# A change to a kernel

A Trainium2 kernel in raw Bass. Each change is traced through the code before it is run; then its result is given, and at the end why.

## The inputs

From the reference program:

~~~python
kernel_name = 'mk_vit_tower_cls_d1_tok_img2048_r4_5ffa75'
~~~

The reference program's inputs, by name, type and shape:

~~~text
x: float32 [8, 256, 64, 2]
cls_tok: float32 [1, 1, 512]
L0_tok_log_dt: float32 [256]
L0_tok_B_ri: float32 [256, 64, 2]
L0_tok_inv_A_real: float32 [256, 64]
L0_tok_A_imag: float32 [256, 64]
L0_attn_c_attn_w: float32 [576, 512]
L0_attn_c_attn_b: float32 [576]
L0_attn_c_proj_w: float32 [512, 512]
L0_attn_c_proj_b: float32 [512]
L0_ffn_router_w: float32 [32, 512]
L0_ffn_expert_bias: float32 [32]
L0_ffn_gate_w: float32 [32, 256, 512]
L0_ffn_up_w: float32 [32, 256, 512]
L0_ffn_down_w: float32 [32, 512, 256]
L0_ffn_shared_gate_w: float32 [256, 512]
L0_ffn_shared_up_w: float32 [256, 512]
L0_ffn_shared_down_w: float32 [512, 256]
~~~

## The kernel

This version passes the check below. Parts that the changes do not touch are left out, as marked.

~~~python
from contextlib import ExitStack
import numpy as np
import concourse.bass as bass
from concourse import mybir
NCH = 8
SEQ = 512
DM = 512
HD = 32
EPS = 1e-5
NEXP = 32
FF = 256
ALPHA = 7.0
NT = 17
TOKENS = 128 * (NT - 1) + NCH
SLOTS = TOKENS * 4 // 128 + NEXP
NS = SLOTS + 6
# ... lines 17 to 22 stand in the diff
    LN2_HI = 0.693359375
    LN2_LO = float(np.log(2.0)) - LN2_HI
    done(V.tensor_scalar(t, x, -88.0, 89.0, ALU.max, ALU.min))
    done(V.tensor_scalar(k, t, float(1 / np.log(2.0)), ROUND, ALU.mult, ALU.add))
    done(V.tensor_scalar(k, k, ROUND, None, ALU.subtract))
    done(V.scalar_tensor_tensor(out=t, in0=k, scalar=-LN2_HI, in1=t, op0=ALU.mult, op1=ALU.add))
    done(V.scalar_tensor_tensor(out=t, in0=k, scalar=-LN2_LO, in1=t, op0=ALU.mult, op1=ALU.add))
    done(V.tensor_scalar(scale, k, 127.0, None, ALU.add))
    done(V.tensor_scalar(scale, scale, 23, None, ALU.logical_shift_left))
    fact = [1.0]
    for n in range(1, 8):
        fact.append(fact[-1] * n)
    done(V.tensor_scalar(k, t, 1 / fact[7], None, ALU.mult))
    for n in range(6, 0, -1):
        done(V.scalar_tensor_tensor(out=k, in0=k, scalar=1 / fact[n], in1=t, op0=ALU.add, op1=ALU.mult))
    done(V.scalar_tensor_tensor(out=out, in0=k, scalar=1.0, in1=scale.bitcast(mybir.dt.float32), op0=ALU.add, op1=ALU.mult))
def ssm_stage(nc, T, H, at, preload):
    f32 = mybir.dt.float32
    ALU = mybir.AluOpType
    NI = 128
    IC = 16
    CHUNKS = NI // IC
# ... lines 45 to 49 left out
    KC = DM // 128
    CLS = NT - 1
    ACT = mybir.ActivationFunctionType
    with ExitStack() as ctx:
        sb = lambda name, shape, dt=f32: ctx.enter_context(nc.sbuf_tensor(name, shape, dt))
        sem = lambda name: ctx.enter_context(nc.semaphore(name))
# ... lines 56 to 68 stand in the diff
        half = 2 * NI * NCH
        tv = prod[:, 0:half].rearrange("q (r s i b) -> q r s i b", r=2, s=2, b=LB // 2)
        tq = prod[:, half:2 * half].rearrange("q (r i c a) -> q r i c a", r=2, i=2 * IC, c=NCH)
        zq = sb("ssm_zq", [128, 3, 2, CHUNKS, 2 * IC])
        kb = [cri[:, n, :].rearrange("q (i b) -> q i b", b=LB) for n in range(2)]
        cst = sb("cls_stats", [128, 10])
        cx = wk[:, 0:4, :].rearrange("q k d -> q (k d)")
        cT = wk[:, 4:8, :]
        cv = wk[:, 8, :]
        ctp = ctx.enter_context(nc.psum_tensor("cls_tp", [128, 512], f32))
        cqk = ctx.enter_context(nc.psum_tensor("cls_qk", [128, 512], f32))
        ps = [ctx.enter_context(nc.psum_tensor(f"ssm_ps{n}", [128, IC, LB], f32)) for n in range(2)]
# ... lines 81 to 92 left out
        block = ctx.enter_context(nc.Block())
        @block.sync
        def _(sp):
            sp.dma_start(par[:, 1:, :], T["ssm_par"]).then_inc(in_ready, 16)
            for p in range(2):
                sp.dma_start(par[64 * p:64 * p + 64, 0, :],
# ... lines 99 to 102 left out
            rows = T["hs"].rearrange("i q b -> q i b")
            hs = T["hs"].rearrange("i (p c a) b -> p i c (a b)", p=2, c=NCH)
            tiles = H[:, 0:2 * NCH, :].rearrange("i (c p) l -> i p c l", p=2)
            def load_rows(ch):
                sp.wait_ge(k_stored[ch % 2], 16 * (ch // 2 + 1))
                i0 = ch * IC
                for p in range(2):
                    sp.dma_start(tiles[ch:NI:CHUNKS, p], hs[p, i0:i0 + IC]).then_inc(h_loaded, 16)
            for ch in range(CHUNKS):
                sp.wait_ge(prod_taken, ch + 1)
                sp.dma_start(rows[:, ch * IC:(ch + 1) * IC, :], kb[ch % 2]).then_inc(k_stored[ch % 2], 16)
# ... lines 114 to 117 left out
        def _(act):
# ... lines 119 to 139 left out
            for b in range(2):
                for j in range(4):
                    rows = slice(32 * j, 32 * j + 32)
                    nc.scalar.activation(at["kz"][rows, b, j, 0:1], cqk[rows, 0:1], ACT.Identity, bias=bias[rows, 4:5])
# ... lines 144 to 155 left out
        def _(dve):
            V = nc.vector
            steps = [0]
            def done(ins):
                steps[0] += 1
                ins.then_inc(dve_step, 1)
                dve.wait_ge(dve_step, steps[0])
            w = lambda k: wk[:, k, :]
            V.memset(at["r2"][:], 0.0)
            V.memset(at["kT"][:, :, 1 + 2 * 128:], 0.0)
# ... lines 166 to 172 stand in the diff
            V.tensor_scalar(w(2), w(0), -1.0, 1.0, ALU.mult, ALU.add)
            V.tensor_tensor(w(3), w(0), w(0), ALU.mult)
            done(V.tensor_tensor(w(4), w(1), w(1), ALU.mult))
            V.tensor_tensor(w(5), w(2), w(2), ALU.mult)
# ... lines 177 to 185 left out
            V.tensor_tensor(w(3), par[:, 3, :], w(2), ALU.mult)
            V.tensor_tensor(w(4), par[:, 4, :], w(1), ALU.mult)
            V.tensor_tensor(w(5), par[:, 3, :], w(1), ALU.mult)
            done(V.tensor_tensor(w(6), par[:, 4, :], w(2), ALU.mult))
# ... lines 190 to 198 left out
            cls = H[:, CLS, :]
# ... lines 200 to 207 left out
            for r in range(2):
                gg = ng[:, r, :].unsqueeze(1).unsqueeze(3).to_broadcast([128, 2, NI, NCH])
# ... lines 210 to 220 left out
            for k in range(1, 3):
                m = 1 << k
                old = v0[:, :, :, 1:m]
                for r in range(2):
                    zz = z[:, k, r, :].unsqueeze(1).unsqueeze(3).to_broadcast([128, 2, NI, m - 1])
# ... lines 226 to 230 left out
            for ch in range(CHUNKS):
# ... lines 232 to 236 left out
                for k in range(3):
# ... lines 238 to 246 left out
                    re, im = slice(0, IC), slice(IC, 2 * IC)
# ... lines 248 to 263 left out
        def _(pe):
            ident, watt, wo = at["ident"], at["watt"], at["wo"]
            pe.wait_ge(cls_xn, 1)
            for kc in range(KC):
                last = nc.tensor.transpose(ctp[:, kc * 128:(kc + 1) * 128], cx[:, kc * 128:(kc + 1) * 128], ident[:])
# ... lines 269 to 276 left out
            nc.tensor.transpose(ctp[:, 0:128], cv, ident[:]).then_inc(cls_pe, 1)
# ... lines 278 to 280 left out
            for ch in range(CHUNKS):
# ... lines 282 to 285 left out
                for i in range(IC):
                    for p in range(2):
                        h = slice(64 * p, 64 * p + 64)
# ... lines 289 to 293 left out
        def _(pool):
            pool.wait_ge(preloaded, 16 * len(preload))
            nc.gpsimd.tensor_scalar(at["battn"][:, 0:4], at["battn"][:, 0:4], float(HD) ** -0.5, None, ALU.mult).then_inc(bias_scaled, 1)
# ... lines 297 to 300 left out
def attention_inputs(nc, ctx, T, H):
    shapes = {
        "watt": [128, DM // 128, 6 * 128], "wo": [128, DM // 128, DM], "battn": [128, 6], "bo": [128, DM],
        "ident": [128, 128], "mask": [128, 1 + 2 * 128],
# ... lines 305 to 308 left out
    tiles = {n: ctx.enter_context(nc.sbuf_tensor("at_" + n, s, mybir.dt.float32)) for n, s in shapes.items()}
    loads = [(t[:], T[n].partition_broadcast(128) if n == "bo" else T[n]) for n, t in tiles.items()]
    f32, fr = mybir.dt.float32, mybir.dt.float32r
    made = {
        "power": ([128, 1], f32),
        "wh": ([128, DM // 128, 6 * 128], fr), "wl": ([128, DM // 128, 6 * 128], fr),
        "oh": ([128, DM // 128, DM], fr), "ol": ([128, DM // 128, DM], fr),
        "kz": ([128, 2, 4, 1 + 128], f32), "kT": ([128, 2, 2 + 2 * 128], f32), "r2": ([128, 2, 128], f32),
    }
    tiles.update({n: ctx.enter_context(nc.sbuf_tensor("at_" + n, s, dt)) for n, (s, dt) in made.items()})
    return tiles, loads + [(H[:, NT - 1, :], T["cls"].partition_broadcast(128))]
def attention_stage(nc, T, H, inputs):
    f32, bf16, fr = mybir.dt.float32, mybir.dt.bfloat16, mybir.dt.float32r
    ALU, ACT, AX = mybir.AluOpType, mybir.ActivationFunctionType, mybir.AxisListType
    KC = DM // 128
# ... lines 324 to 327 left out
    NK = 1 + 2 * 128
    CLS = 2 * NCH
    SCALE = float(HD) ** -0.5
# ... lines 331 to 353 left out
    with ExitStack() as ctx:
        sb = lambda name, shape, dt=f32: ctx.enter_context(nc.sbuf_tensor("at_" + name, shape, dt))
        pb = lambda name, shape, dt=f32: ctx.enter_context(nc.psum_tensor("at_" + name, shape, dt))
        sem = lambda name: ctx.enter_context(nc.semaphore("at_" + name))
        bias, bo, ident, selh, selv, quad = (inputs[n] for n in ("battn", "bo", "ident", "selh", "selv", "quad"))
# ... lines 359 to 365 left out
        xn = sb("xn", [128, 2, DM])
# ... lines 367 to 381 left out
        S = [pb(f"S{m}", [128, 512]) for m in range(4)]
# ... lines 383 to 399 left out
        turn, dve_turn, pool_turn = sem("turn"), sem("dve_turn"), sem("pool_turn")
# ... lines 401 to 403 left out
        with nc.Block() as block:
            @block.tensor
            def _(pe):
                with pe.Fori(0, ITERS) as it:
                    def project_in(b):
                        for p in range(2):
# ... lines 410 to 412 left out
                            for kc in range(KC):
                                last = nc.tensor.transpose(tp[bank][:, kc * 128:(kc + 1) * 128],
                                                           xn[:, p, kc * 128:(kc + 1) * 128], ident[:])
# ... lines 416 to 432 left out
                        for p in range(2):
                            last = nc.tensor.transpose(tp[bank][:, 128 * p:128 * p + 128],
                                                       vT[:, 128 * p:128 * p + 128], ident[:])
# ... lines 436 to 452 left out
                    def transpose_probs(g):
                        n, j = divmod(g, 4)
                        pe.wait_ge(exp_done, it * (4 * GROUPS) + 4 * g + 12)
                        for kc in range(1 + n % 2):
                            bank, uses = transposed(it, ("p", g, kc))
                            pe.wait_ge(tp_free[bank], uses)
                            for m in range(4):
                                last = nc.tensor.transpose(tp[bank][:, m * 128:(m + 1) * 128],
                                                           pg[:, g % 2, m, 1 + 128 * kc:129 + 128 * kc], ident[:])
# ... lines 462 to 464 left out
                    def context(n):
# ... lines 466 to 471 left out
                        nc.tensor.transpose(tp[bank][:, 0:128], r2[:, n % 2, :], ident[:]).then_inc(tp_full[bank], 1)
# ... lines 473 to 517 left out
            def _(act):
# ... lines 519 to 521 left out
                with act.Fori(0, ITERS) as it:
                    def evacuate(use, dst, view):
                        bank, uses = transposed(it, use)
                        if bank == 0:
                            act.wait_ge(tp_full[0], uses)
                            A.copy(dst, view(tp[0])).then_inc(tp_free[0], 1)
                    def project_in(b):
# ... lines 529 to 533 left out
                        for m in range(6):
# ... lines 535 to 538 left out
                            if m == 4:
                                for j in range(4):
                                    rows = slice(32 * j, 32 * j + 32)
                                    A.activation(kz[rows, b % 2, j, 1:], banks[m % 2][rows, 0:128], ACT.Identity, bias=bias[rows, 4:5])
# ... lines 543 to 545 left out
                            else:
                                dst = kT[:, b % 2, 1:NK] if m == 4 else vT[:]
                                A.activation(dst, src, ACT.Identity, bias=bias[:, m:m + 1]).then_inc(qk_free, 1)
# ... lines 549 to 590 left out
            def _(dve):
# ... lines 592 to 612 left out
                with dve.Fori(0, ITERS) as it:
                    def evacuate(use, dst, view):
                        bank, uses = transposed(it, use)
                        if bank == 1:
                            dve.wait_ge(tp_full[1], uses)
                            V.tensor_copy(dst, view(tp[1])).then_inc(tp_free[1], 1)
                    def tile(b, p):
                        return H[:, bass.ds(it * (2 * NB) + 2 * b + p, 1), :].rearrange("q o d -> q (o d)")
# ... lines 621 to 625 left out
                    def rows(b):
# ... lines 627 to 679 left out
                    def project_out(n):
# ... lines 681 to 683 left out
                        h = H[:, bass.ds(k, 1), :].rearrange("q o d -> q (o d)")
                        V.tensor_tensor(h, h, qk[:], ALU.add).then_inc(qk_free, 1)
                    batch_moments(0)
                    rows(0)
                    for n in range(STEPS):
                        if n % 2 == 0:
                            project_in(n // 2)
                        for j in range(4):
# ... lines 692 to 703 left out
                            if j == 1 and n % 2 == 1 and n // 2 + 1 < NB:
                                rows(n // 2 + 1)
# ... lines 706 to 714 left out
            def _(pool):
                P = nc.gpsimd
                def inverse_root(tiles, count):
                    pool.wait_ge(var_ready, count)
                    P.tensor_tensor(rstd[:, 0:tiles], ve[:, 0:tiles], power[:].to_broadcast([128, tiles]),
# ... lines 720 to 725 left out
                with pool.Fori(0, ITERS) as it:
                    def rows(b):
                        for p in range(2):
                            k = it * (2 * NB) + 2 * b + p
                            pool.wait_ge(xn_ready, k + 2)
                            pool.sem_inc(pool_turn, 1)
                            h = H[:, bass.ds(k, 1), :].rearrange("q o d -> q (o d)")
                            P.tensor_tensor(h, h, bo[:], ALU.add).then_inc(hb_ready, 1)
                    def split_keys(b):
                        pool.wait_ge(qk_free, it * QK_USES + QK[("qkv", b, 5)] + 3)
                        pool.sem_inc(pool_turn, 1)
                        P.tensor_copy(qh[:, b % 2], qT[:, b % 2, :, 128:256]).then_inc(high_ready, 1)
                        P.tensor_copy(kp[:, 0], kT[:, b % 2]).then_inc(high_ready, 1)
                        pool.wait_ge(high_ready, it * (3 * NB) + 3 * b + 2)
                        pool.sem_inc(pool_turn, 1)
                        P.tensor_tensor(ql[:, b % 2], qT[:, b % 2, :, 128:256], qh[:, b % 2].bitcast(f32), ALU.subtract)
                        P.tensor_tensor(kp[:, 1], kT[:, b % 2], kp[:, 0].bitcast(f32), ALU.subtract).then_inc(high_ready, 1)
                        pool.wait_ge(high_ready, it * (3 * NB) + 3 * b + 3)
                        pool.sem_inc(pool_turn, 1)
                        for part, k_ in enumerate((kh, kl)):
                            P.tensor_tensor(k_[:, b % 2], kp[:, part].bitcast(f32).unsqueeze(1).to_broadcast([128, 4, NK + 1]),
                                            quad[:].unsqueeze(2).to_broadcast([128, 4, NK + 1]), ALU.mult).then_inc(keys_ready, 1)
                        pool.wait_ge(keys_ready, it * (2 * NB) + 2 * b + 2)
                    for b in range(NB):
# ... lines 750 to 756 stand in the diff
    FC = FF // 128
    CLS = NT - 1
    GROUPS = [list(range(t, min(t + 4, NT))) for t in range(0, NT, 4)]
# ... lines 760 to 762 left out
    TERMS = 8
    NE = NEXP
    with ExitStack() as ctx:
# ... lines 766 to 772 stand in the diff
        rowid = sb("rowid", [128, 1])
        isrow = sb("isrow", [128, 1])
        rw = sb("rw", [128, KC, NE])
        eb = sb("eb", [128, NE])
        sgu = sb("sgu", [128, KC, 2 * FF])
        sdn = sb("sdn", [128, FC, DM])
# ... lines 779 to 784 left out
        xa = sb("xa", [128, NT, DM + NE])
        xT = sb("xT", [128, KC, NT * 128])
        L = sb("L", [128, NT, NE])
        w = [sb(f"w{k}", [128, NT, NE]) for k in range(4)]
        zero = w[3][:].rearrange("p t e -> p (t e)")
        score = sb("score", [128, NT, NE])
# ... lines 791 to 793 left out
        pick = sb("pick", [128, NT, 4, NE], bf16)
        mask = sb("mask", [128, NT, NE], bf16)
        tsum = sb("tsum", [128, NT, 1])
        cnt = sb("cnt", [128, 6, NE])
        cnti = sb("cnti", [128, NE], i32)
        pos = sb("pos", [128, NT, 4])
        posi = sb("posi", [128, 3, NT * 4], i32)
        posf = sb("posf", [128, 2, NT, 4])
        rowsel = sb("rowsel", [128, NT, 4, 128], bf16)
# ... lines 803 to 815 stand in the diff
        gu = bank[0:4]
        rank = bank[6:8]
        lT = gc[0:NE, 0, :]
        yb = bank[4:6]
        tab, rowp = bank[6], bank[7]
        in_ready, w_ready, zero_done, x2_done, acc_done = (sem(n) for n in ("in_ready", "w_ready", "zero_done", "x2_done", "acc_done"))
# ... lines 822 to 830 left out
        gu_full, gu_taken, gate_ready, silu_ready, act_ready = (sem(n) for n in ("gu_full", "gu_taken", "gate_ready", "silu_ready", "act_ready"))
        y_full, y_taken, down_done = sem("y_full"), sem("y_taken"), sem("down_done")
        info_ready, row_full, rank_read = sem("info_ready"), sem("row_full"), sem("rank_read")
# ... lines 834 to 840 stand in the diff
                sp.dma_start(sgu[:], T["sgu"]).then_inc(w_ready, 16)
                sp.dma_start(sdn[:], T["sdn"]).then_inc(w_ready, 16)
# ... lines 843 to 850 stand in the diff
                    sp.dma_start(T["x2"][128 * t:128 * t + n, :], xa[0:n, t, :]).then_inc(x2_done, 16)
                for t in range(NT):
# ... lines 853 to 859 stand in the diff
            def _(pe):
                M = nc.tensor.matmul
                pe.wait_ge(in_ready, 7 * 16)
                def transpose_rows(q):
                    for t in GROUPS[q]:
# ... lines 865 to 867 left out
                        for kc in range(KC):
                            last = nc.tensor.transpose(tx[t % 2][:, 128 * kc:128 * kc + 128],
                                                       xa[:, t, 128 * kc:128 * kc + 128], ident[:])
                        last.then_inc(tx_full, 1)
                def logits(q):
# ... lines 873 to 877 left out
                    for kc in range(KC):
                        last = M(lg[0:NE, 0:n], rw[:, kc, :], xT[:, kc, 128 * tiles[0]:128 * tiles[0] + n],
                                 start=(kc == 0), stop=(kc == KC - 1))
                    last.then_inc(lg_full, 1)
                def transpose_logits(q):
# ... lines 883 to 885 left out
                    for k in range(len(GROUPS[q])):
                        last = nc.tensor.transpose(lt[:, NE * k:NE * k + NE], lT[:, 128 * k:128 * k + 128], ident[0:NE, 0:NE])
# ... lines 888 to 935 left out
                M(rank[0][:], upper[:], flat[:, 0:512], start=True, stop=False, skip_group_check=True)
                for d in range(1, NT - 1):
                    M(rank[0][:, NE * d:512], onesb[:], flat[:, 0:512 - NE * d], start=False, stop=(d == NT - 2),
                      skip_group_check=True)
                M(rank[1][:, 0:NE], upper[:], mask[:, NT - 1, :], start=True, stop=False, skip_group_check=True)
                for t in range(NT - 1):
                    M(rank[1][:, 0:NE], onesb[:], mask[:, t, :], start=False, stop=(t == NT - 2), skip_group_check=True)
                for t in range(NT):
                    last = M(rank[1][:, NE:2 * NE], onesb[:], mask[:, t, :], start=False, stop=(t == NT - 1),
# ... lines 945 to 950 left out
                down(3)
                pe.wait_ge(rank_read, 1)
                table(range(0, HALF))
# ... lines 954 to 960 stand in the diff
            @block.scalar
            def _(act):
                A = nc.scalar
                def normalize(t):
                    k = [p for p, part in enumerate(STATS) if t in part][0]
                    act.wait_ge(shift_ready, k + 1)
                    A.activation(xa[:, t, 0:DM], H[:, t, :], ACT.Identity, bias=nmr[:, t:t + 1],
                                 scale=rstd[:, t:t + 1]).then_inc(xa_ready, 1)
                normalize(1)
                for q in range(len(GROUPS) + 2):
# ... lines 971 to 977 left out
                    if q >= 2:
                        tiles = GROUPS[q - 2]
                        act.wait_ge(lt_full, q - 1)
                        A.copy(L[:, tiles[0]:tiles[-1] + 1, :].rearrange("p t e -> p (t e)"),
                               lt[:, 0:NE * len(tiles)]).then_inc(lt_taken, 1)
                    if 1 <= q <= len(GROUPS):
                        n = 128 * len(GROUPS[q - 1])
                        act.wait_ge(lg_full, q)
                        A.copy(lT[:, 0:n], lg[0:NE, 0:n]).then_inc(lg_taken, 1)
                def select_slots(g):
# ... lines 988 to 992 left out
                    A.activation(slotsel[:, t0:t0 + len(tiles), :, 0, :], eqs[g % 2][:, 0:len(tiles)], ACT.Copy,
                                 scale=rowid[:]).then_inc(eq_read, 1)
                    for k, t in enumerate(tiles):
                        A.activation(slotsel[:, t % SB, :, 1, :], eqs[g % 2][:, k], ACT.Copy, scale=float(t + 1)).then_inc(slotsel_ready, 1)
# ... lines 997 to 1013 left out
            def _(dve):
                V = nc.vector
                steps = [0]
                def done(ins):
                    steps[0] += 1
                    ins.then_inc(dve_step, 1)
                    dve.wait_ge(dve_step, steps[0])
# ... lines 1021 to 1023 left out
                def moments(part):
                    for t in part:
                        V.bn_stats(st6[:, t, :], H[:, t, :]).then_inc(dve_step, 1)
# ... lines 1027 to 1034 left out
                def normalize(k):
                    part = STATS[k]
                    r = slice(part[0], part[-1] + 1)
# ... lines 1038 to 1040 left out
                    for t in part:
                        if t % 2 == 0:
                            V.tensor_scalar(xa[:, t, 0:DM], H[:, t, :], mv[:, t, 0:1], rstd[:, t:t + 1],
# ... lines 1044 to 1046 left out
                        moments(STATS[k])
                    if k >= 1:
                        normalize(k - 1)
                V.memset(zero, 0.0).then_inc(zeroed, 1)
# ... lines 1051 to 1057 stand in the diff
                    if q:
                        dve.wait_ge(silu_ready, q)
                    for c in range(FC):
                        last = V.tensor_scalar(gc[:, c, 0:n], gu[c][:, 0:n], -ALPHA, ALPHA, ALU.max, ALU.min)
                    last.then_inc(gate_ready, 1)
                    for c in range(FC):
                        last = V.tensor_scalar(uc[:, c, 0:n], gu[FC + c][:, 0:n], -ALPHA, ALPHA, ALU.max, ALU.min)
# ... lines 1065 to 1069 left out
                    V.tensor_tensor(actT[q % 2][:, :, 0:n], gc[:, :, 0:n], uc[:, :, 0:n], ALU.mult).then_inc(act_ready, 1)
                def add_shared(q, half):
                    for t in GROUPS[q][2 * half:2 * half + 2]:
                        dve.wait_ge(y_full, t + 1)
                        V.tensor_tensor(H[:, t, :], H[:, t, :], yb[t % 2][:], ALU.add).then_inc(y_taken, 1)
                def match_slots(g):
                    tiles = GROUPS[g]
                    r, n = slice(tiles[0], tiles[-1] + 1), len(tiles)
# ... lines 1078 to 1080 left out
                    V.tensor_tensor(eqs[g % 2][:, 0:n], iota[:, 0:NS].unsqueeze(1).unsqueeze(1).to_broadcast([128, n, 4, NS]),
                                    posf[:, 0, r, :].unsqueeze(3).to_broadcast([128, n, 4, NS]), ALU.is_equal).then_inc(eq_ready, 1)
                def match_rows(tiles):
                    r, n = slice(tiles[0], tiles[-1] + 1), len(tiles)
# ... lines 1085 to 1091 stand in the diff
                exponential(V, done, e, e, s, p, scale)
                done(V.tensor_scalar(s, e, 2.0, None, ALU.add))
                done(V.reciprocal(s2, s))
                done(V.tensor_tensor(s, e, s2, ALU.mult))
# ... lines 1096 to 1109 left out
                done(V.tensor_tensor(w[0][:], score[:], eb[:].unsqueeze(1).to_broadcast([128, NT, NE]), ALU.add))
# ... lines 1111 to 1121 left out
                for k in range(4):
                    V.tensor_tensor(pick[:, :, k, :], iota[:, 0:NE].unsqueeze(1).to_broadcast([128, NT, NE]),
                                    topf[:, :, k:k + 1].to_broadcast([128, NT, NE]), ALU.is_equal).then_inc(dve_step, 1)
# ... lines 1125 to 1128 left out
                done(V.tensor_scalar(cls_pick, cls_pick, isrow[:], None, ALU.mult))
# ... lines 1130 to 1134 left out
                done(V.tensor_reduce(out=tsum[:].rearrange("p t o -> p (t o)"), in_=w[1][:], axis=AX.X, op=ALU.add))
                done(V.tensor_scalar(tsum[:], tsum[:], 1e-20, None, ALU.add))
                done(V.reciprocal(tsum[:], tsum[:]))
                V.tensor_tensor(xa[:, :, DM:], w[1][:], tsum[:].to_broadcast([128, NT, NE]), ALU.mult).then_inc(probs_ready, 1)
                clipped(2)
                dve.wait_ge(rank_full, 1)
                n_, tiles_, end_, tmp_ = cnt[:, 0, :], cnt[:, 1, :], cnt[:, 2, :], cnt[:, 3, :]
                done(V.tensor_copy(n_, rank[1][:, NE:2 * NE]))
                done(V.tensor_scalar(cnti[:], n_, 127.0, None, ALU.add))
                done(V.tensor_scalar(cnti[:], cnti[:], 7, None, ALU.logical_shift_right))
                done(V.tensor_copy(tiles_, cnti[:]))
                src, dst = tiles_, end_
                for k in range(5):
                    d = 1 << k
                    V.tensor_copy(dst[:, 0:d], src[:, 0:d])
                    done(V.tensor_tensor(dst[:, d:], src[:, d:], src[:, :NE - d], ALU.add))
                    src, dst = dst, (tmp_ if dst is end_ else end_)
                end_ = src
                done(V.tensor_tensor(cnt[:, 4, :], end_, tiles_, ALU.subtract))
                done(V.tensor_scalar(cnt[:, 4, :], cnt[:, 4, :], 128.0, None, ALU.mult))
                V.tensor_tensor(w[0][:, 0:NT - 1, :], rank[0][:].rearrange("p (t e) -> p t e", e=NE),
                                cnt[:, 4, :].unsqueeze(1).to_broadcast([128, NT - 1, NE]), ALU.add)
                V.tensor_tensor(w[0][:, NT - 1, :], rank[1][:, 0:NE], cnt[:, 4, :], ALU.add).then_inc(rank_read, 1)
                dve.wait_ge(rank_read, 1)
                add_shared(1, 0)
                for k in range(4):
                    done(V.tensor_tensor(w[1][:], w[0][:], pick[:, :, k, :], ALU.mult))
                    done(V.tensor_reduce(out=pos[:, :, k:k + 1].rearrange("p t o -> p (t o)"), in_=w[1][:], axis=AX.X, op=ALU.add))
# ... lines 1163 to 1169 left out
                V.tensor_scalar(posf[:, 0, CLS, :], posf[:, 0, CLS, :], 1.0, isrow[:], ALU.add, ALU.mult).then_inc(dve_step, 1)
                steps[0] += 1
                dve.wait_ge(dve_step, steps[0])
                V.tensor_scalar(posf[:, 0, CLS, :], posf[:, 0, CLS, :], -1.0, None, ALU.add).then_inc(pos_ready, 1)
                dve.wait_ge(pos_ready, 1)
# ... lines 1175 to 1181 stand in the diff
                match_slots(1)
                match_rows(GROUPS[1])
                clipped(3)
                match_slots(2)
# ... lines 1186 to 1197 left out
                V.tensor_scalar(spare[:], rowid[:], float(TOKENS + 128), None, ALU.add).then_inc(dve_step, 1)
# ... lines 1199 to 1202 left out
                done(V.tensor_copy(slot_rows[:], tabf[:, 2, :]))
                dve.wait_ge(row_full, 1)
                V.tensor_scalar(infor[:, 0, :], rowp[0:1, 0:128], float(NE - 1), None, ALU.min)
                done(V.tensor_scalar(infor[:, 3, :], rowp[0:1, 0:128], float(NE), None, ALU.is_lt))
                V.tensor_reduce(out=infor[:, 4, 0:1], in_=infor[:, 3, :].rearrange("o (g f) -> o g f", f=UN)[:, :, 0],
                                axis=AX.X, op=ALU.add)
                done(V.tensor_copy(infor[:, 1, :], rowp[0:1, 128:256]))
# ... lines 1210 to 1212 left out
                done(V.tensor_scalar(infoi[:], infoi[:], WBUF - 1, None, ALU.bitwise_and))
                si = slot_info[:].rearrange("o (s f) -> o s f", f=4)
                V.tensor_copy(si[:, :, 0], infor[:, 0, :])
                V.tensor_copy(si[:, :, 1], infor[:, 2, :])
# ... lines 1217 to 1222 stand in the diff
                pool.wait_ge(dve_step, 1)
                for k, part in enumerate(STATS):
                    r = slice(part[0], part[-1] + 1)
                    pool.wait_ge(var_ready, k + 1)
                    P.tensor_tensor(rstd[:, r], ve[:, r], mhalf[:].to_broadcast([128, len(part)]), ALU.pow).then_inc(rstd_ready, 1)
                pool.wait_ge(pos_ready, 1)
                for t in range(HALF, NT):
# ... lines 1230 to 1236 stand in the diff
    FC = FF // 128
    ITERS = SLOTS // UN
    WCOLS = KC * 2 * FF + FC * DM
    assert SLOTS % UN == 0 and WBUF >= AHEAD + 3
# ... lines 1241 to 1247 stand in the diff
        sidx = [sb(f"sidx{n}", [128, 1], i32) for n in range(UN)]
        xg = [sb(f"xg{n}", [128, DM + NEXP]) for n in range(4)]
        share = sb("share", [128, 4])
        xT = [sb(f"xT{n}", [128, KC, 128]) for n in range(2)]
        gc = sb("gc", [128, FF])
        uc = sb("uc", [128, FF])
# ... lines 1254 to 1256 left out
        ys = [sb(f"ys{n}", [128, DM]) for n in range(UN)]
        pb = lambda name: ctx.enter_context(nc.psum_tensor("ex_" + name, [128, 512], f32))
        tx, ta = pb("tx"), pb("ta")
        gu = [pb(f"gu{n}") for n in range(2)]
        yb = [pb(f"y{n}") for n in range(2)]
# ... lines 1262 to 1268 stand in the diff
        gu_full, gate_ready, gu_taken, silu_ready, act_ready = (sem(n) for n in ("gu_full", "gate_ready", "gu_taken", "silu_ready", "act_ready"))
        y_full, y_ready = sem("y_full"), sem("y_ready")
        pe_turn, pool_turn, sp_turn = (sem(n) for n in ("pe_turn", "pool_turn", "sp_turn"))
        W_SEED, TX_SEED, GU_SEED, TA_SEED, Y_SEED, SENT_SEED = 4, 2, 1, 1, 2, UN
        def used(engine, it):
            return engine.If(engine.value_load(slot_info[0:1, bass.ds(it * (4 * UN) + 3, 1)], min_val=0, max_val=1))
        def turns(engine):
            return engine.value_load(slot_info[0:1, 4 * 127 + 3:4 * 128], min_val=1, max_val=ITERS)
        with nc.Block() as block:
            @block.sync
            def _(sp):
                sp.dma_start(ident[:], T["ident"]).then_inc(ident_ready, 16)
                def load(slot, n):
                    expert = sp.value_load(slot_info[0:1, bass.ds(slot * 4, 1)], min_val=0, max_val=NEXP - 1)
                    first = sp.value_load(slot_info[0:1, bass.ds(slot * 4 + 1, 1)], min_val=0, max_val=1)
                    buf = sp.value_load(slot_info[0:1, bass.ds(slot * 4 + 2, 1)], min_val=0, max_val=WBUF - 1)
                    sp.dma_start(wt[:, bass.ds(buf * WCOLS, WCOLS)],
                                 T["wexp"][bass.ds(expert, 1), :, :].rearrange("o p n -> p (o n)"),
                                 cond=first).then_inc(w_ready[n % UN], 16)
                for slot in range(AHEAD):
                    if slot >= UN:
                        sp.wait_ge(w_ready[slot % UN], 16)
# ... lines 1291 to 1297 stand in the diff
                            sp.wait_ge(y_full, it * UN + n - 2 + W_SEED)
                            sp.sem_inc(sp_turn, 1)
# ... lines 1300 to 1306 stand in the diff
                    sp.wait_ge(w_ready[n], turns(sp) * 16 + (32 if n < AHEAD - UN else 16))
                    sp.sem_inc(sp_turn, 1)
            @block.tensor
            def _(pe):
                M = nc.tensor.matmul
                def transpose_rows(n, count):
                    pe.wait_ge(tx_taken, count)
                    pe.sem_inc(pe_turn, 1)
                    for kc in range(KC):
                        last = nc.tensor.transpose(tx[:, 128 * kc:128 * kc + 128], xg[n % 4][:, 128 * kc:128 * kc + 128], ident[:])
                    last.then_inc(tx_full, 1)
                def weights(slot):
                    buf = pe.value_load(slot_info[0:1, bass.ds(slot * 4 + 2, 1)], min_val=0, max_val=WBUF - 1)
                    return pe.snap(buf * WCOLS)
                def gate_up(n, base, chunks):
                    for kc in chunks:
                        last = M(gu[n % 2][:], xT[n % 2][:, kc, :], wt[:, bass.ds(base + kc * 2 * FF, 2 * FF)],
# ... lines 1324 to 1335 left out
                with pe.Fori(0, ITERS) as it:
                    with used(pe, it):
                        base = weights(it * UN)
                        for n in range(UN):
                            s = it * UN + n
                            nxt = weights(s + 1)
                            pe.wait_ge(w_ready[(n + 1) % UN], (it + (n + 1) // UN) * 16 + 16)
# ... lines 1343 to 1348 left out
                            for c in range(FC):
                                last = nc.tensor.transpose(ta[:, 128 * c:128 * c + 128], act_[:, 128 * c:128 * c + 128], ident[:])
# ... lines 1351 to 1356 left out
                            for c in range(FC):
                                last = M(yb[n % 2][:], actT[:, c, :], wt[:, bass.ds(base + KC * 2 * FF + c * DM, DM)],
# ... lines 1359 to 1362 left out
            def _(act):
# ... lines 1364 to 1367 left out
                with act.Fori(0, ITERS) as it:
                    with used(act, it):
                        for n in range(UN):
                            s = it * UN + n
# ... lines 1372 to 1380 left out
            def _(dve):
# ... lines 1382 to 1389 left out
                with dve.Fori(0, ITERS) as it:
                    with used(dve, it):
                        for n in range(UN):
                            s = it * UN + n
                            dve.wait_ge(gu_full, s + 1)
                            V.tensor_scalar(gc[:], gu[n % 2][:, 0:FF], -ALPHA, ALPHA, ALU.max, ALU.min).then_inc(gate_ready, 1)
                            V.tensor_scalar(uc[:], gu[n % 2][:, FF:2 * FF], -ALPHA, ALPHA, ALU.max, ALU.min).then_inc(gu_taken, 1)
                            dve.wait_ge(gu_taken, s + 2)
                            dve.wait_ge(silu_ready, s + 1)
                            V.tensor_tensor(act_[:], sil[:], uc[:], ALU.mult).then_inc(act_ready, 1)
                            take_rows(n + 2, s + 3)
            @block.gpsimd
            def _(pool):
                P = nc.gpsimd
                def gather(slot, n, count):
                    P.tensor_copy(gidx[n % 4][:], slot_rows[:, bass.ds(slot, 1)]).then_inc(idx_ready, 1)
                    pool.wait_ge(idx_ready, count + 1)
                    pool.sem_inc(pool_turn, 1)
                    P.indirect_dma_start(xg[n % 4][:], None, T["x2"], bass.IndirectOffsetOnAxis(ap=gidx[n % 4][:], axis=0)
                                         ).then_inc(gathered[n % 4], 16)
                def take_share(slot, n):
                    expert = pool.value_load(slot_info[0:1, bass.ds(slot * 4, 1)], min_val=0, max_val=NEXP - 1)
                    P.tensor_copy(share[:, n % 4:n % 4 + 1], xg[n % 4][:, bass.ds(expert + DM, 1)]).then_inc(share_ready, 1)
                def take_rows_index(slot, n):
                    P.tensor_copy(sidx[n % UN][:], slot_rows[:, bass.ds(slot, 1)]).then_inc(sidx_ready, 1)
# ... lines 1415 to 1426 left out
                gather(5, 1, 5)
                with pool.Fori(0, ITERS) as it:
                    with used(pool, it):
# ... lines 1430 to 1445 stand in the diff
                            pool.sem_inc(pool_turn, 1)
                            gather(s + 6, n + 2, s + 6)
                last = turns(pool)
# ... lines 1449 to 1475 stand in the diff
    def chunks(a):
        return a.reshape(a.shape[0] // 128, 128, a.shape[1]).transpose(1, 0, 2)
    order = np.arange(128).reshape(16, 8).T.reshape(-1)
    par = np.stack([L0_tok_inv_A_real, L0_tok_A_imag, L0_tok_B_ri[..., 0], L0_tok_B_ri[..., 1]])
    wt, b = chunks(L0_attn_c_attn_w.T), L0_attn_c_attn_b
    k, v = slice(DM, DM + HD), slice(DM + HD, DM + 2 * HD)
# ... lines 1482 to 1485 left out
    gu = np.concatenate([L0_ffn_gate_w, L0_ffn_up_w], axis=1)
    gu = gu.reshape(NEXP, 2 * FF, DM // 128, 128).transpose(0, 3, 2, 1).reshape(NEXP, 128, -1)
    dn = L0_ffn_down_w.reshape(NEXP, DM, FF // 128, 128).transpose(0, 3, 2, 1).reshape(NEXP, 128, -1)
    row, col = np.arange(128)[:, None], np.arange(128)[None, :]
    return {
        "ssm_par": par.reshape(4, 2, 128, 64)[:, :, order].transpose(1, 3, 0, 2).reshape(128, 4, 128),
        "log_dt": L0_tok_log_dt.reshape(2, 128)[:, order],
        "c_ri": x.reshape(NCH, 2, 128, 64, 2)[:, :, order].transpose(1, 3, 4, 2, 0).reshape(128, 2, 128 * NCH),
        "watt": np.concatenate([wt[:, :, 0:DM]] + [wt[:, :, k]] * 4 + [wt[:, :, v]] * 4, axis=2),
        "battn": np.concatenate([b[:DM].reshape(4, 128).T, np.tile(b[k], 4)[:, None], np.tile(b[v], 4)[:, None]], axis=1),
        "wo": chunks(L0_attn_c_proj_w.T),
        "bo": L0_attn_c_proj_b.reshape(1, DM),
        "cls": cls_tok.reshape(1, DM),
        "selh": selh,
        "quad": (row // 32 == np.arange(4)).astype(np.float32),
        "selv": np.roll(selh, 32, axis=0),
        "mask": np.concatenate([np.zeros((128, 129), np.float32), np.where(col <= row, 0.0, -3e38).astype(np.float32)], axis=1),
        "ident": np.eye(128, dtype=np.float32),
        "upper": (row < col).astype(np.float32),
        "iota": np.broadcast_to(col, (128, 128)).astype(np.float32),
        "rowid": row.astype(np.float32),
        "isrow": (row < NCH).astype(np.float32),
        "router": chunks(L0_ffn_router_w.T),
        "ebias": L0_ffn_expert_bias.reshape(1, NEXP),
        "sgu": chunks(np.concatenate([L0_ffn_shared_gate_w, L0_ffn_shared_up_w], axis=0).T),
        "sdn": chunks(L0_ffn_shared_down_w.T),
        "wexp": np.concatenate([gu, dn], axis=2),
    }
def kernel(**inputs):
# ... lines 1515 to 1518 left out
    T = {n[3:-5]: nc.dram_tensor(n, a.shape, mybir.dt.from_np(a.dtype), kind="ExternalInput").ap() for n, a in arrays.items()}
    T["acc"] = nc.dram_tensor("out_dram", (TOKENS + 128, DM), mybir.dt.float32, kind="ExternalOutput").ap()
    build(nc, T)
    r = run_bass_kernel_spmd(nc, [arrays], core_ids=[0])
    rows = r.results[0]["out_dram"]
    return np.concatenate([rows[256 * NCH:TOKENS].reshape(NCH, 1, DM), rows[:256 * NCH].reshape(NCH, 256, DM)], axis=1)
~~~

## The check

Each version is built for the chip and then run in the instruction-level simulator with its race detector on. The run must end, and the outputs must be finite and agree with the reference within bounds. A version can fail by a data race, a semaphore race, a deadlock, NaN or inf, wrong values, a read of memory that it has not written, or a refusal by the build. The simulator fills memory that was never written with NaN and refuses most reads of bytes that still belong to an earlier tile. The race detector takes semaphore waits and drains, with what follows from them, as order. Queue order serves between TensorE's matmuls and transposes, except in the row-tile case below; on another engine it does not order a compute instruction's write after an earlier compute instruction's read, whatever the distance. It also counts as data races, when nothing orders them, two engines on one PSUM bank and 32-partition quadrant, reads included; two matmuls from different row tiles of one tiling mode into one bank and quadrant; and two Pool instructions in which different Q7 cores both read or both write the same 16 partitions, the cores being counted from each operand's start partition. A wait on an engine's compute instruction covers its earlier compute instructions. Most reads of SBUF or PSUM bytes last written under another tensor's name are refused, padding included.

## Change 1, to the kernel above

~~~diff
--- before.py
+++ after.py
@@ -17,6 +17,7 @@
 WBUF = 8
 AHEAD = 5
 UN = 4
+LAND_SEED = 3
 def exponential(V, done, out, x, t, k, scale):
     ALU = mybir.AluOpType
     ROUND = 1.5 * 2.0 ** 23
@@ -56,13 +57,13 @@
         par = sb("ssm_par", [128, 5, NI])
         cri = sb("ssm_c", [128, 2, NI * NCH])
         ex = sb("ssm_exp", [128, 2, NI])
-        exi = sb("ssm_exp_scale", [128, 2, NI], mybir.dt.int32)
         wk = sb("ssm_work", [128, 10, NI])
         ng = wk[:, 7:9, :]
         z = sb("ssm_z", [128, PW, 2, NI])
         v0 = sb("ssm_v_low", [128, 2, NI, LOW])
         q0 = sb("ssm_q_low", [128, 2, NI, NCH])
         prod = sb("ssm_products", [128, 4 * NI * NCH])
+        exi = prod[:, 0:2 * NI].bitcast(mybir.dt.int32).rearrange("q (r i) -> q r i", r=2)
         tl = prod[:].rearrange("q (r s i c) -> q r s i c", r=2, s=2, c=NCH)
         vb = [sb(f"ssm_v{n}", [128, 2, IC, LB]) for n in range(2)]
         qb = [sb(f"ssm_q{n}", [128, 2, IC, NCH, LA]) for n in range(2)]
@@ -166,7 +167,7 @@
             V.memset(at["kz"][:], 0.0)
             V.memset(at["power"][:], -0.5).then_inc(zeroed, 1)
             dve.wait_ge(in_ready, 48)
-            exponential(V, done, ex[:], par[:, 0:2, :], wk[:, 0:2, :], wk[:, 2:4, :], exi[:])
+            exponential(V, done, ex[:], par[:, 0:2, :], wk[:, 0:2, :], wk[:, 2:4, :], exi)
             dt_, dec = ex[:, 0, :], ex[:, 1, :]
             V.scalar_tensor_tensor(out=w(0), in0=dec, scalar=-0.5, in1=dt_, op0=ALU.mult, op1=ALU.mult)
             done(V.scalar_tensor_tensor(out=w(1), in0=par[:, 2, :], scalar=0.5, in1=dt_, op0=ALU.mult, op1=ALU.mult))
@@ -750,7 +751,7 @@
                         inverse_root(2, it * NB + b + 2)
                         rows(b)
                         split_keys(b)
-def route_stage(nc, T, H, slot_info, slot_rows):
+def route_stage(nc, T, H, slot_info, slot_first, slot_rows):
     f32, bf16, i32, u32 = mybir.dt.float32, mybir.dt.bfloat16, mybir.dt.int32, mybir.dt.uint32
     ALU, ACT, AX = mybir.AluOpType, mybir.ActivationFunctionType, mybir.AxisListType
     KC = DM // 128
@@ -766,7 +767,6 @@
         sb = lambda name, shape, dt=f32: ctx.enter_context(nc.sbuf_tensor("rt_" + name, shape, dt))
         sem = lambda name: ctx.enter_context(nc.semaphore("rt_" + name))
         ident = sb("ident", [128, 128])
-        upf = sb("upf", [128, 128])
         upper = sb("upper", [128, 128], bf16)
         onesb = sb("onesb", [128, 128], bf16)
         iota = sb("iota", [128, 128])
@@ -803,13 +803,14 @@
         slotsel = sb("slotsel", [128, SB, 4, 2, NS], bf16)
         eqs = [sb(f"eqs{n}", [128, 4, 4, NS], bf16) for n in range(2)]
         nmr = sb("nmr", [128, NT])
-        info = sb("info", [128, 3, NE])
-        infoc = sb("infoc", [128, 2])
+        info = sb("info", [128, 4, NE])
+        infoc = sb("infoc", [128, 3])
         infor = sb("infor", [1, 5, 128])
         infoi = sb("infoi", [1, 128], i32)
         tabf = sb("tabf", [128, 3, NS])
         gc = sb("gc", [128, FC, 512])
         uc = sb("uc", [128, FC, 512])
+        upf = uc[:, 0, 0:128]
         actT = [sb(f"actT{n}", [128, FC, 512]) for n in range(2)]
         bank = [ctx.enter_context(nc.psum_tensor(f"rt_p{k}", [128, 512], f32)) for k in range(8)]
         tx, lg, lt = bank[0:2], bank[2], bank[3]
@@ -834,7 +835,7 @@
         with nc.Block() as block:
             @block.sync
             def _(sp):
-                for dst, name in ((ident[:], "ident"), (upf[:], "upper"), (iota[:], "iota"), (rowid[:], "rowid"), (isrow[:], "isrow")):
+                for dst, name in ((ident[:], "ident"), (upf, "upper"), (iota[:], "iota"), (rowid[:], "rowid"), (isrow[:], "isrow")):
                     sp.dma_start(dst, T[name]).then_inc(in_ready, 16)
                 sp.dma_start(rw[:], T["router"]).then_inc(in_ready, 16)
                 sp.dma_start(eb[:], T["ebias"].partition_broadcast(128)).then_inc(in_ready, 16)
@@ -843,8 +844,6 @@
                 sp.wait_ge(zeroed, 1)
                 sp.dma_start(T["x2"][TOKENS:TOKENS + 128, :], zero).then_inc(zero_done, 16)
                 sp.dma_start(T["acc"][TOKENS:TOKENS + 128, :], zero[:, 0:DM]).then_inc(zero_done, 16)
-                for t in range(NT):
-                    sp.dma_start(T["acc2"][128 * t:128 * t + 128, :], zero[:, 0:DM]).then_inc(zero_done, 16)
                 sp.wait_ge(probs_ready, 1)
                 for t in range(NT):
                     n = 128 if t < CLS else TOKENS - 128 * CLS
@@ -853,7 +852,7 @@
                     n = 128 if t < CLS else TOKENS - 128 * CLS
                     sp.wait_ge(y_taken, t + 1)
                     sp.dma_start(T["acc"][128 * t:128 * t + n, :], H[0:n, t, :]).then_inc(acc_done, 16)
-                sp.wait_ge(zero_done, 32 + 16 * NT)
+                sp.wait_ge(zero_done, 32)
                 sp.wait_ge(x2_done, 16 * NT)
                 sp.wait_ge(acc_done, 16 * NT)
             @block.tensor
@@ -954,7 +953,7 @@
                 down(4)
                 table(range(HALF, NT))
                 pe.wait_ge(info_ready, 1)
-                for k in range(2):
+                for k in range(3):
                     last = M(rowp[0:1, 128 * k:128 * k + 128], infoc[:, k:k + 1], ident[:], start=(k == 0), stop=True,
                              skip_group_check=True)
                 last.then_inc(row_full, 1)
@@ -1051,7 +1050,7 @@
                 V.memset(slot_info[:], 0)
                 V.memset(onesb[:], 1.0)
                 dve.wait_ge(in_ready, 7 * 16)
-                V.tensor_copy(upper[:], upf[:])
+                V.tensor_copy(upper[:], upf)
                 def clipped(q):
                     n = 128 * len(GROUPS[q])
                     dve.wait_ge(gu_full, q + 1)
@@ -1085,7 +1084,7 @@
                     V.tensor_tensor(rowsel[:, r], iota[:].unsqueeze(1).unsqueeze(1).to_broadcast([128, n, 4, 128]),
                                     posf[:, 1, r, :].unsqueeze(3).to_broadcast([128, n, 4, 128]), ALU.is_equal).then_inc(rowsel_ready, n)
                 dve.wait_ge(lt_taken, len(GROUPS))
-                dve.wait_ge(zero_done, 32 + 16 * NT)
+                dve.wait_ge(zero_done, 32)
                 e, s, s2, p = (flat(x) for x in w)
                 scale = flat(w[2]).bitcast(i32)
                 done(V.scalar_tensor_tensor(out=e, in0=flat(L), scalar=-1.0, in1=flat(L), op0=ALU.mult, op1=ALU.min))
@@ -1175,7 +1174,9 @@
                 V.tensor_scalar(info[:, 0, :], end_, rowid[:], None, ALU.is_le)
                 done(V.tensor_scalar(info[:, 1, :], tiles_, 0.0, None, ALU.is_gt))
                 done(V.tensor_tensor(info[:, 2, :], info[:, 0, :], info[:, 1, :], ALU.mult))
+                done(V.tensor_tensor(info[:, 3, :], info[:, 0, :], tiles_, ALU.mult))
                 V.tensor_reduce(out=infoc[:, 0:1], in_=info[:, 0, :], axis=AX.X, op=ALU.add)
+                V.tensor_reduce(out=infoc[:, 2:3], in_=info[:, 3, :], axis=AX.X, op=ALU.add)
                 V.tensor_reduce(out=infoc[:, 1:2], in_=info[:, 2, :], axis=AX.X, op=ALU.add).then_inc(info_ready, 1)
                 match_slots(0)
                 match_rows(GROUPS[0])
@@ -1217,6 +1218,7 @@
                 V.tensor_copy(si[:, :, 2], infoi[:])
                 done(V.tensor_copy(si[:, :, 3], infor[:, 3, :]))
                 V.tensor_copy(si[:, 127, 3:4], infor[:, 4, 0:1])
+                V.tensor_scalar(slot_first[:], rowp[0:1, 256:384], float(LAND_SEED), None, ALU.add)
             @block.gpsimd
             def _(pool):
                 P = nc.gpsimd
@@ -1230,7 +1232,7 @@
                     for k in range(4):
                         last = P.tensor_scalar(rowsel[:, t, k, :], iota[:], posf[:, 1, t, k:k + 1], None, ALU.is_equal)
                     last.then_inc(rowsel_late, 1)
-def expert_stage(nc, T, slot_info, slot_rows):
+def expert_stage(nc, T, slot_info, slot_first, slot_rows):
     f32, i32 = mybir.dt.float32, mybir.dt.uint32
     ALU, ACT = mybir.AluOpType, mybir.ActivationFunctionType
     KC = DM // 128
@@ -1241,7 +1243,7 @@
     with ExitStack() as ctx:
         sb = lambda name, shape, dt=f32: ctx.enter_context(nc.sbuf_tensor("ex_" + name, shape, dt))
         sem = lambda name: ctx.enter_context(nc.semaphore("ex_" + name))
-        added, landed = sem("added"), sem("landed")
+        landed = sem("landed")
         ident = sb("ident", [128, 128])
         wt = sb("wt", [128, WBUF * WCOLS])
         gidx = [sb(f"gidx{n}", [128, 1], i32) for n in range(4)]
@@ -1262,7 +1264,7 @@
         ident_ready = sem("ident_ready")
         w_ready = [sem(f"w_ready{n}") for n in range(UN)]
         gathered = [sem(f"gathered{n}") for n in range(4)]
-        scattered = [sem(f"scattered{n}") for n in range(2)]
+        scattered = [sem(f"scattered{n}") for n in range(UN)]
         idx_ready, share_ready, sidx_ready, sent = (sem(n) for n in ("idx_ready", "share_ready", "sidx_ready", "sent"))
         tx_full, tx_taken = sem("tx_full"), sem("tx_taken")
         ta_full, ta_taken = sem("ta_full"), sem("ta_taken")
@@ -1291,7 +1293,7 @@
                         sp.sem_inc(sp_turn, 1)
                     load(slot, slot)
                 sp.sem_inc(y_full, W_SEED)
-                sp.sem_inc(landed, 2)
+                sp.sem_inc(landed, LAND_SEED)
                 with sp.Fori(0, ITERS) as it:
                     with used(sp, it):
                         for n in range(UN):
@@ -1300,7 +1302,7 @@
                             sp.wait_ge(w_ready[(n + AHEAD) % UN], (it + (n + AHEAD) // UN - 1) * 16 + 16)
                             sp.sem_inc(sp_turn, 1)
                             load(it * UN + n + AHEAD, n + AHEAD)
-                            sp.wait_ge(scattered[n % 2], (it * (UN // 2) + n // 2) * 16 + 16)
+                            sp.wait_ge(scattered[n], it * 16 + 16)
                             sp.sem_inc(landed, 1)
                             sp.sem_inc(sent, 1)
                 for n in range(UN):
@@ -1430,16 +1432,19 @@
                         for n in range(UN):
                             s = it * UN + n
                             pool.wait_ge(sidx_ready, s + 1)
-                            pool.wait_ge(landed, s + 1)
+                            pool.wait_ge(landed, pool.value_load(slot_first[0:1, bass.ds(s, 1)], min_val=LAND_SEED,
+                                                                  max_val=SLOTS + LAND_SEED))
                             pool.sem_inc(pool_turn, 1)
                             pool.wait_ge(y_ready, s + 1 + Y_SEED)
                             pool.sem_inc(pool_turn, 1)
-                            P.indirect_dma_start(T["acc2"] if n % 2 else T["acc"],
+                            P.indirect_dma_start(T["acc"],
                                                  bass.IndirectOffsetOnAxis(ap=sidx[n][:], axis=0), ys[n][:],
-                                                 None, compute_op=ALU.add).then_inc(scattered[n % 2], 16)
+                                                 None, compute_op=ALU.add).then_inc(scattered[n], 16)
                             pool.wait_ge(gathered[(n + 2) % 4], (it + (n + 2) // 4) * 16 + 16)
                             pool.sem_inc(pool_turn, 1)
                             take_share(s + 2, n + 2)
+                            pool.wait_ge(landed, s + 1)
+                            pool.sem_inc(pool_turn, 1)
                             take_rows_index(s + 1, n + 1)
                             pool.wait_ge(tx_taken, s + 3 + TX_SEED)
                             pool.wait_ge(share_ready, s + 3)
@@ -1449,27 +1454,23 @@
                 for n in range(4):
                     pool.wait_ge(gathered[n], last * 16 + (32 if n < 2 else 16))
                     pool.sem_inc(pool_turn, 1)
-                pool.wait_ge(landed, last * UN + 2)
+                pool.wait_ge(landed, last * UN + LAND_SEED)
                 pool.sem_inc(pool_turn, 1)
-                for k in range(8):
-                    rows = slice(272 * k, 272 * k + 272)
-                    P.dma_start(T["acc"][rows, :], T["acc2"][rows, :], accum_op=ALU.add, max_dma_last_dim=8192).then_inc(added, 16)
-                pool.wait_ge(added, 16 * 8)
 def build(nc, T):
     f32, u32, i32 = mybir.dt.float32, mybir.dt.uint32, mybir.dt.int32
     T["hs"] = nc.dram_tensor("ssm_rows", (128, 128, 64), f32).ap()
     T["x2"] = nc.dram_tensor("x2_rows", (TOKENS + 128, DM + NEXP), f32).ap()
-    T["acc2"] = nc.dram_tensor("acc2_rows", (TOKENS + 128, DM), f32).ap()
     with ExitStack() as ctx:
         slot_info = ctx.enter_context(nc.sbuf_tensor("slot_info", [1, 4 * 128], i32))
+        slot_first = ctx.enter_context(nc.sbuf_tensor("slot_first", [1, 128], i32))
         slot_rows = ctx.enter_context(nc.sbuf_tensor("slot_rows", [128, NS], u32))
         with nc.sbuf_tensor("H", [128, NT, DM], f32) as H:
             with ExitStack() as inputs_ctx:
                 inputs, loads = attention_inputs(nc, inputs_ctx, T, H)
                 ssm_stage(nc, T, H, inputs, loads)
                 attention_stage(nc, T, H, inputs)
-            route_stage(nc, T, H, slot_info, slot_rows)
-        expert_stage(nc, T, slot_info, slot_rows)
+            route_stage(nc, T, H, slot_info, slot_first, slot_rows)
+        expert_stage(nc, T, slot_info, slot_first, slot_rows)
 def laid_out(x, cls_tok, L0_tok_log_dt, L0_tok_B_ri, L0_tok_inv_A_real, L0_tok_A_imag, L0_attn_c_attn_w, L0_attn_c_attn_b,
              L0_attn_c_proj_w, L0_attn_c_proj_b, L0_ffn_router_w, L0_ffn_expert_bias, L0_ffn_gate_w, L0_ffn_up_w,
              L0_ffn_down_w, L0_ffn_shared_gate_w, L0_ffn_shared_up_w, L0_ffn_shared_down_w):
~~~

### Trace

1. The diff, in order.
 - `LAND_SEED = 3`.
 - `exi` becomes an int32 view of `prod[:, 0:256]`, and the call passes `exi`.
 - `route_stage` takes `slot_first`.
 - `upf` becomes `uc[:, 0, 0:128]`.
 - `info` grows to 4 rows, `infoc` to 3 columns.
 - The 17 zero DMAs to `acc2` go; both `zero_done` waits become 32.
 - PE writes a third row, `rowp[0:1, 256:384]`.
 - DVE computes `info[:, 3]` and `infoc[:, 2]`, and writes `slot_first` from the third row.
 - `expert_stage` takes `slot_first`; `added` goes; `scattered` has four semaphores; `landed` is seeded with 3; SP waits on `scattered[n]`.
 - Pool's wait before a scatter takes its value from `slot_first`. Every scatter targets `acc`. A `landed >= s + 1` wait moves in front of `take_rows_index`.
 - The closing `acc2` accumulation is removed, and `acc2` with it.
 - `build` allocates `slot_first`, [1, 128] int32.

2. `exi` in `prod`. `prod` holds 4096 fp32 per partition; the view takes 256. Inside `exponential`, `done(V.tensor_scalar(scale, k, 127.0, ...))` writes it, the shift rewrites it, and the final product reads it as float32; each step is waited on. The bytes are written under `prod`'s name before they are read. The printed products that fill `prod` follow the last `done` of `exponential`, so that read is covered.

3. `upf` in `uc`. The DMA writes 128 fp32, DVE waits `in_ready, 7 * 16` and then issues `V.tensor_copy(upper[:], upf)` without an increment. `clipped` later overwrites `uc` on the same engine. Does anything besides queue order separate this read and write? The calls come after `dve.wait_ge(zero_done, 32)` and the `done(V.scalar_tensor_tensor(out=e, ...))` that follows; a wait on that instruction covers the earlier copy. The printed `clipped(2)` and `clipped(3)` come after it; calls for 0 and 1 are in left-out lines, and the lines printed before that `done` call neither.

4. Zero counts. Two DMAs remain, 2 * 16 = 32. Both waits say 32, so `zero` (which is `w[3]`) is reused only after both reads ended. No printed reader of `acc2` is left.

5. The first-slot value. `info[:, 0]` at partition p is 1 for each expert with `end_ <= p`. It is covered by the `done` on `info[:, 1]`. `info[:, 3] = info[:, 0] * tiles_` is itself done. `tiles_` is `cnt[:, 1]`, while the scan alternates only between rows 2 and 3. So `infoc[p, 2]` is the number of slots owned by experts that end at or before p, which is the first slot of p's expert. The last reduce carries `info_ready`, and covers the other two.

6. The third matmul. Its output is 128 columns at 256 of one 512-column bank. `start=(k == 0)` clears the bank's bits, so k = 1 and 2 overwrite clear columns; the Trainium skill's PSUM page says a matmul without the first flag overwrites where the bit is clear. The `last.then_inc(row_full, 1)` now follows three matmuls, and DVE waits for it. `slot_first` takes fp32 PSUM data into int32 SBUF, legal for VectorE. Pool reads it only in the later block.

7. Range: TOKENS = 2056, SLOTS = 64 + 32 = 96, ITERS = 24. Slot indices reach 95, inside 128 entries. Values run from 3 to at most 96 + 3 = 99, the stated `max_val`. A register value in a wait already occurs in `turns(sp) * 16 + ...`.

8. Space. `slot_first` adds 512 bytes throughout; ssm frees 1024, route frees 512 and adds 132 (`info` 128, `infoc` 4). Attention and expert gain 512. The totals cannot be formed with left-out allocations.

9. Progress of `landed`. After SP has seen k scatters land, `landed` is k + 3. Scatter s waits for first(s) + 3, so for slots 0..first(s)-1, all below s. At s = 0 that is 3, the seed. At s = 3 the wait `landed >= 4` needs slot 0; SP's iteration 0 needs `y_full >= 2`, below its seed 4. The tail `last * UN + 3` asks for every slot run. No cycle appears.

10. Reuse of `sidx` and the semaphores. `take_rows_index(s + 1)` writes `sidx[(s + 1) % 4]`, last read by scatter s - 3. `landed >= s + 1` means at least s - 2 landed, through slot s - 3. `scattered[n]` likewise has one DMA in flight: scatter s + 4 follows the wait at s + 3, which proves slot s. `ys` still returns by `sent`.

11. Can two scatters to `acc` be in flight on the same rows? For ordinary experts, two slots of one expert hold different tokens; only its last slot has padding. The next expert's first slot waits for everything earlier. So spare rows written by one expert's last slot are finished before the next expert begins. This holds for a middle example: an expert owning slots 40 to 42 lets 40, 41 and 42 overlap, with disjoint rows.

12. The last group. `used` tests the flag of slot `it * UN` only, so a group whose first slot is used runs all four. Let the total be R. For slots R and beyond, all `info[:, 0]` are 1, hence first = R for every one of them. These slots hold only padding: `spare` is `rowid + TOKENS + 128`, and `acc` has rows TOKENS to TOKENS + 127 zeroed beside `x2`'s. The exact merge into `slot_rows` is in left-out lines, but `spare` is a per-partition value, so it is the same for each empty slot.

13. With R = 81: the group starts at 80, slots 81, 82 and 83 are empty, and each scatters 128 rows with `compute_op=ALU.add`. Scatter 82 waits `landed >= 81 + 3`, meaning slots 0..80 landed. Slot 81 is not included. Does another wait cover it? At s = 81 the moved wait is `landed >= 82`, which means 79 landed. `y_ready`, `gathered` and `share_ready` concern other data. Nothing orders 81 before 82. The removed code's `landed >= s + 1` over two alternating tensors, seeded with 2, had closed exactly this pair.

14. The Trainium skill's DMA page says nothing holds an accumulate's bytes between its read and write, and only the earlier semaphore orders it. So R mod 4 equal to 1 or 2 leaves two empty slots unordered on the same `acc` rows; 0 or 3 leaves at most one empty slot. R depends on the routing. If the detector takes a scatter's footprint as the whole tensor, the overlap within an expert of step 11 is reported as well.

15. Weighing. The staging aliases, PSUM row, counts and semaphore reuse hold. The exposed place is the relaxed scatter order: empty slots of the last group share a first value and spare rows. The spare rows are not returned, so values would survive; the forecast is a DRAM data race between two accumulating scatters, dependent on the slot total or on how wide the detector takes an indirect access.

Verdict before the run: it fails with a data race (chance of passing: 45 in 100).

### Result

The version passed the check. It also gave the right result on a Trainium2 chip.

## Why change 1 passed

A near version failed with a data race:

~~~text
RaceCondition: Single-core race (core 0)
WRITE(ex_sidx0) without proper synchronization with prior op READ(ex_sidx0) that updates ex_scattered0 to 16, but this WRITE only waited on ex_scattered0 >= 0.
Prior Instruction I-8201 :  PL DMACopy out=[dt.float32@out_dram_set:[[512, 2184], [1, 512]]] in=[dt.float32@ex_ys0_set:[[512, 128], [1, 512]], dt.uint32@ex_sidx0_set:[[1, 128], [1, 1]], R[Pool_last_index_8199]] queue=qPoolDynamic mode=Copy oob_is_err=True cce_op=AluOpType.add single_packet=False ant_dge_precooked=False  update:S[ex_scattered0]+=16
[cut]
~~~

From that version to this one:

~~~diff
--- before.py
+++ after.py
@@ -18,4 +18,5 @@
 AHEAD = 5
 UN = 4
+LAND_SEED = 3
 def exponential(V, done, out, x, t, k, scale):
     ALU = mybir.AluOpType
@@ -1218,5 +1219,5 @@
                 done(V.tensor_copy(si[:, :, 3], infor[:, 3, :]))
                 V.tensor_copy(si[:, 127, 3:4], infor[:, 4, 0:1])
-                V.tensor_scalar(slot_first[:], rowp[0:1, 256:384], 1.0, None, ALU.add)
+                V.tensor_scalar(slot_first[:], rowp[0:1, 256:384], float(LAND_SEED), None, ALU.add)
             @block.gpsimd
             def _(pool):
@@ -1293,5 +1294,5 @@
                     load(slot, slot)
                 sp.sem_inc(y_full, W_SEED)
-                sp.sem_inc(landed, 1)
+                sp.sem_inc(landed, LAND_SEED)
                 with sp.Fori(0, ITERS) as it:
                     with used(sp, it):
@@ -1432,5 +1433,6 @@
                             s = it * UN + n
                             pool.wait_ge(sidx_ready, s + 1)
-                            pool.wait_ge(landed, pool.value_load(slot_first[0:1, bass.ds(s, 1)], min_val=1, max_val=SLOTS + 1))
+                            pool.wait_ge(landed, pool.value_load(slot_first[0:1, bass.ds(s, 1)], min_val=LAND_SEED,
+                                                                  max_val=SLOTS + LAND_SEED))
                             pool.sem_inc(pool_turn, 1)
                             pool.wait_ge(y_ready, s + 1 + Y_SEED)
@@ -1442,4 +1444,6 @@
                             pool.sem_inc(pool_turn, 1)
                             take_share(s + 2, n + 2)
+                            pool.wait_ge(landed, s + 1)
+                            pool.sem_inc(pool_turn, 1)
                             take_rows_index(s + 1, n + 1)
                             pool.wait_ge(tx_taken, s + 3 + TX_SEED)
@@ -1451,5 +1455,5 @@
                     pool.wait_ge(gathered[n], last * 16 + (32 if n < 2 else 16))
                     pool.sem_inc(pool_turn, 1)
-                pool.wait_ge(landed, last * UN + 1)
+                pool.wait_ge(landed, last * UN + LAND_SEED)
                 pool.sem_inc(pool_turn, 1)
 def build(nc, T):
~~~

The easiest break is reuse of the four `sidx` buffers once scatters may overlap. `take_rows_index(s + 1, n + 1)` overwrites the buffer last read by scatter s - 3. The new `pool.wait_ge(landed, s + 1)` stands directly before it. `landed` starts at LAND_SEED = 3 and SP adds one after each `sp.wait_ge(scattered[n], it * 16 + 16)`. The value s + 1 therefore means s - 2 scatters landed, slots 0 to s - 3. At s = 3 it needs `landed` = 4, so slot 0 has ended before `sidx[0]` is rewritten.

The near version relied on the `slot_first` wait alone. That wait covers only slots before the current expert, so a long expert could bring `sidx0` round again. Its message reports that reuse: a write of `ex_sidx0` after a scatter's read that raises `ex_scattered0` to 16, with only `ex_scattered0 >= 0` waited on. The deciding rule, a wait on the DMA's completion before its index bytes are rewritten, comes from the message and the stated check; the DMA page likewise treats the full increment as completion.

The relaxed order on `out_dram` was not reported. 8224 assignments over 32 experts force some expert to at least three slots, so printed waits leave scatters unordered there.

The trace in hindsight. Step 10 closed the real risk correctly. Steps 14 and 15 went wrong: step 13's "Nothing orders 81 before 82", which is true of the printed waits, was turned into a reported race. It was assumed, without checking, that the detector counts two indirect accumulating scatters. Step 14's wide-footprint alternative would have flagged every run, because some expert has at least three slots by count; the pass shows that no such overlap was reported for these scatters. Why the detector is silent (rows, accumulation, or a slot total that leaves fewer than two empty slots) is not shown.

Step 14 also miscounts: R mod 4 = 1 leaves three empty slots, as step 13's own 81, 82 and 83 show; only 2 leaves two. Step 2 speaks of the "printed products that fill `prod`", but those products' writes of `prod` are in left-out lines.

The passing version still has that pair wherever R mod 4 is 1 or 2. If the left-out merge gives empty slots only spare rows, as step 12 infers, it would touch only rows from TOKENS up, which `rows[256 * NCH:TOKENS]` and `rows[:256 * NCH]` never return, so the outputs could not show it. The DMA page's warning about accumulates still applies to those bytes.

To carry over. When a wait that ordered indirect scatters is relaxed, recheck every small buffer those DMAs still read, the index tile above all, against a completion count that covers the DMA one buffer depth back. Separately, ask whether rows left unordered can reach a returned value.
